# Patch-embedding convolutions, masked softmax-free attention and ternary feed-forward over image-text tokens

A Trainium2 kernel in raw Bass, and a series of changes to it. Each change is traced through the code, then its result is given.

The kernel takes 32 images as 16 pairs; in turn `it` it convolves pair `it` into tokens, runs attention for pair `it - 1` and starts the quantised feed-forward for pair `it - 2`, which ends in the next turn; a turn is spread over six slots. The 192 channels are split into an A part of 128 and a B part of 64, and the B parts of the two images share the 128 partitions. In each of five depthwise layers the vector engine accumulates the A taps into `accA`, while the scalar engine writes nine B products into `prod` and Pool sums them into `accB`; the tensor engine then multiplies both by the pointwise weights. Attention passes through 26 units per pair that alternate between the two `pT` buffers in PSUM: the tensor engine counts a filled unit in `at_full` and the scalar engine counts an emptied one in `at_act`. All order between engines comes from counting semaphores most of whose targets are computed from the pair, layer, unit and tile numbers.

## The inputs

The reference program's inputs, by name, type and shape:

~~~text
x: float32 [32, 3, 224, 224]
txt: float32 [32, 128, 192]
L0_tok_pl_w: float32 [192, 3, 16, 16]
L0_tok_pl_b: float32 [192]
L0_tok_pl_dw: float32 [192, 1, 3, 3]
L0_tok_pl_pw: float32 [192, 192, 1, 1]
L0_tok_pl_pwb: float32 [192]
L0_tok_pg_w1: float32 [192, 768, 1, 1]
L0_tok_pg_b1: float32 [192]
L0_tok_pg_dw: float32 [192, 1, 3, 3]
L0_tok_pg_pw: float32 [192, 192, 1, 1]
L0_tok_pg_pwb: float32 [192]
L0_tok_pg_w2: float32 [192, 192, 1, 1]
L0_tok_pg_b2: float32 [192]
L0_tok_alpha: float32 [1, 192, 1, 1]
L0_tok_f1_dw: float32 [192, 1, 3, 3]
L0_tok_f1_pw: float32 [192, 192, 1, 1]
L0_tok_f1_pwb: float32 [192]
L0_tok_f2_dw: float32 [192, 1, 3, 3]
L0_tok_f2_pw: float32 [192, 192, 1, 1]
L0_tok_f2_pwb: float32 [192]
L0_tok_f3_dw: float32 [192, 1, 3, 3]
L0_tok_f3_pw: float32 [192, 192, 1, 1]
L0_tok_f3_pwb: float32 [192]
L0_tok_ln_g: float32 [192]
L0_tok_ln_b: float32 [192]
L0_tok_cls: float32 [1, 1, 192]
L0_attn_qw1: float32 [192, 192]
L0_attn_qb1: float32 [192]
L0_attn_qw2: float32 [192, 192]
L0_attn_qb2: float32 [192]
L0_attn_kw1: float32 [192, 192]
L0_attn_kb1: float32 [192]
L0_attn_kw2: float32 [192, 192]
L0_attn_kb2: float32 [192]
L0_attn_vw1: float32 [192, 192]
L0_attn_vb1: float32 [192]
L0_attn_vw2: float32 [192, 192]
L0_attn_vb2: float32 [192]
L0_attn_ln_w: float32 [192]
L0_attn_ln_b: float32 [192]
L0_ffn_w_in: float32 [1024, 192]
L0_ffn_g_in: float32 [192]
L0_ffn_w_out: float32 [192, 512]
L0_ffn_g_out: float32 [512]
~~~

## The kernel

This version passes the check below. Parts that the changes do not touch are left out, as marked.

~~~python
import concourse.bass as bass
from concourse import mybir
from contextlib import ExitStack
F32 = mybir.dt.float32
BF16 = mybir.dt.bfloat16
ALU = mybir.AluOpType
ACT = mybir.ActivationFunctionType
AXX = mybir.AxisListType.X
P = 128
D = 192
DB = D - P
IMAGES, SIDE, PATCH, CHANNELS = 32, 14, 16, 3
PAIRS = IMAGES // 2
N_PATCH = SIDE * SIDE
N_TXT = 128
T = 1 + N_PATCH + N_TXT
TILES = 3
ROWS = [P, P, T - 2 * P]
K_EMBED = CHANNELS * PATCH * PATCH
KC = K_EMBED // P
HID = 512
SPAN = 64
SEAM = P + SPAN - 1
LN_EPS, RMS_EPS, Q_EPS = 1e-5, 1e-6, 1e-5
MAGIC = 12582912.0
TAPS = 9
B_SUMS = 5
PW_ = SIDE + 2
PAD_A = (2 * SIDE + 3) * PW_
PAD_B = PW_ * PW_
ROWS_A = 2 * SIDE + 1
IMG1 = (SIDE + 1) * SIDE
ACC_A = 1 + ROWS_A * SIDE
ACC_B = 1 + N_PATCH
VECTORS = ["pl_b", "pl_pwb", "pg_b1", "pg_pwb", "pg_b2", "alpha", "f1_pwb", "f2_pwb",
           "qb1", "kb1", "vb1", "qb2", "kb2"]
DWS = ["pg_dw", "pl_dw", "f1_dw", "f2_dw", "f3_dw"]
COLS = 2 * len(VECTORS) + 2 * TAPS * len(DWS)
BROADS = ["f3_pwb", "ln_g", "ln_b", "vb2", "attn_ln_w", "attn_ln_b", "g_in"]
SQUARES = ["pl_pw", "pg_pw", "pg_w2", "f1_pw", "f2_pw", "qw1", "kw1", "vw1", "qw2", "kw2"]
AA, B0A, B1A, AB0, AB1, BB = range(6)
U_XT, U_Q1, U_K1, U_V1, U_Q2, U_K2, U_V2, U_SC, U_Y = 0, 3, 6, 9, 12, 15, 18, 21, 23
UNITS = 26
EMB_BB, EMB_GA, EMB_LA = range(3)
EMBS = 3
G_, L_, F1_, F2_, F3_ = range(5)
PW_G, PW_W2, PW_L, PW_F1, PW_F2, PW_F3 = range(6)
PWS = 6
NT = 2 * TILES
F1_STEPS, S2_STEPS, WQ_STEPS, GATE_STEPS = 16, 6, 13, 8
SLOTS = 6
ENTRY = 4
def ffn_tile(s, lag):
    n = s - ENTRY - lag
    return (1, n + NT) if n < 0 else (0, n)
def first(pair):
    return isinstance(pair, int) and pair == 0
def build(nc, xt, txt, cls, squares, f3w, v2w, plw, w1w, haar, cols, broads, gout, win, wout, mask,
          ident, out):
    ctx = ExitStack()
    with ctx:
        def sb(name, shape, dt=F32):
            return ctx.enter_context(nc.sbuf_tensor(name, shape, dt))
        def sem(name):
            return ctx.enter_context(nc.semaphore(name))
# ... lines 66 to 83 left out
        c_ws = sb("c_ws", [P, 10])
        x_sb = sb("x_sb", [P, KC, 2 * N_PATCH])
        padA = [sb(f"padA{i}", [P, PAD_A]) for i in range(3)]
        padB = [sb(f"padB{i}", [P, PAD_B]) for i in range(3)]
        accA = [sb(f"accA{i}", [P, ACC_A]) for i in range(2)]
        accB = [sb(f"accB{i}", [P, ACC_B]) for i in range(2)]
        prod = sb("prod", [P, TAPS, N_PATCH])
        locA, locB = sb("locA", [P, 2 * N_PATCH]), sb("locB", [P, N_PATCH])
        mixA, mixB = sb("mixA", [P, 2 * N_PATCH]), sb("mixB", [P, N_PATCH])
        g2A, g2B = sb("g2A", [P, 2 * N_PATCH]), sb("g2B", [P, N_PATCH])
        z_tok = sb("z_tok", [P, 2, 2, D])
        st_tok = sb("st_tok", [P, 4, 6])
        mv_tok = sb("mv_tok", [P, 4, 2])
# ... lines 97 to 132 left out
        bank = [ctx.enter_context(nc.psum_tensor(f"bank{i}", [P, 512], F32)) for i in range(8)]
# ... lines 134 to 142 left out
        s_wq = sem("s_wq")
        s_fold = sem("s_fold")
        s_foldev = sem("s_foldev")
        x_loaded = sem("x_loaded")
        emb_full, emb_out = sem("emb_full"), sem("emb_out")
        dwA_tap = sem("dwA_tap")
        mul_act = sem("mul_act")
        dwB_sum = sem("dwB_sum")
        pw_full = sem("pw_full")
        g_act, glob_saved, loc_saved, f1_act = sem("g_act"), sem("glob_saved"), sem("loc_saved"), sem("f1_act")
        h_mixed, r_added = sem("h_mixed"), sem("r_added")
        z_step = sem("z_step")
        z_aff = sem("z_aff")
# ... lines 156 to 173 left out
        def colA(name):
            i = 2 * VECTORS.index(name)
            return c_col[:, i:i + 1]
        def colB(name, lo=0, hi=P):
            i = 2 * VECTORS.index(name) + 1
            return c_col[lo:hi, i:i + 1]
        def tapcol(layer, part, k):
            i = 2 * len(VECTORS) + (2 * layer + part) * TAPS + k
            return c_col[:, i:i + 1]
        def row(name, n=P):
            return c_row[0:n, BROADS.index(name), :]
        def inner_A(t, img):
            lo = (1 + img * (SIDE + 1)) * PW_
            return t[:, lo:lo + SIDE * PW_].rearrange("p (r c) -> p r c", c=PW_)[:, :, 1:1 + SIDE]
        def inner_B(t, lo=0, hi=P):
            return t[lo:hi, PW_:PW_ + SIDE * PW_].rearrange("p (r c) -> p r c", c=PW_)[:, :, 1:1 + SIDE]
        def grid(ap):
            return ap.rearrange("p (r c) -> p r c", c=SIDE)
        def tap_view(t, rows, k):
            lo = (k // 3) * PW_
            return t[:, lo:lo + rows * PW_].rearrange("p (r c) -> p r c", c=PW_)[:, :, k % 3:k % 3 + SIDE]
        def img_cols(ap, img):
            return ap[:, img * N_PATCH:(img + 1) * N_PATCH]
        def wide(ap, n):
            return ap.unsqueeze(1).to_broadcast([ap.shape[0], n, D])
        def tok_cols(t):
            return slice(t * P, t * P + ROWS[t])
        EARLY = [(t_haar[:], haar), (w_glob[:], w1w), (c_col[:], cols),
                 (w_emb[:, :, EMB_LA, :], plw[:, :, 0:P]), (w_emb[:, :, EMB_BB, 0:DB], plw[:, :, P:D])]
        CONSTS = [(w_sq[:], squares), (w_in32[:], win), (w_out32[:], wout), (c_row[:], broads),
                  (w_f3[:], f3w), (w_v2[:], v2w), (c_gout[:], gout), (c_mask[:], mask), (c_id[:], ident)]
        ALL_EARLY, ALL_CONSTS = 16 * len(EARLY), 16 * len(CONSTS)
        Y_UNITS = ((U_Y, ((0, 0), (0, 1))), (U_Y + 1, ((0, 2), (1, 2))), (U_Y + 2, ((1, 0), (1, 1))))
        CELLS = [(img, t, (P, ROWS[2])[t]) for img in range(2) for t in range(2)]
        FILL = [(t[:], 0.0) for t in (*padA, *padB, h_sb, y_sb, v_sb, sc2, mv_tok, mv_a, mv_y, mv_f, w_g)]
# ... lines 209 to 211 left out
        N_ZERO = len(FILL)
# ... lines 213 to 226 left out
            def load_x(pair):
                if not first(pair):
                    sp.wait_ge(emb_full, pair * EMBS)
                sp.dma_start(x_sb[:].rearrange("p k n -> p (k n)"), xt[pair]).then_inc(x_loaded, 16)
# ... lines 231 to 264 left out
        def _(pe):
# ... lines 266 to 275 left out
            def pointwise(i, srcA, srcB):
                square(i, [srcA[0], srcA[1], srcB], [img_cols(pA, 0), img_cols(pA, 1)], pB[:, 0:N_PATCH],
                       N_PATCH, pw_full)
            def acc_chunks(s):
                return ([accA[s][:, 1 + img * IMG1:1 + img * IMG1 + N_PATCH] for img in range(2)],
                        accB[s][:, 1:1 + N_PATCH])
            def embed_chunk(pair, m):
                if m == 0:
                    pe.wait_ge(x_loaded, pair * 16 + 16)
                if not (first(pair) and m == 0):
                    pe.wait_ge(emb_out, pair * EMBS + m)
                for k in range(KC):
                    last = mm(pE[:, 0:2 * N_PATCH], w_emb[:, k, m, :], x_sb[:, k, :], start=k == 0, stop=k == KC - 1)
                last.then_inc(emb_full, 1)
            def unit_free(a, u):
                if not (first(a) and u < 2):
                    pe.wait_ge(at_act, a * UNITS + u - 1)
            def took(a, u):
                pe.wait_ge(at_act, a * UNITS + u + 1)
            def mlp(a, i, u0, src):
                w = w_sq[:, i]
                for c in range(3):
                    dst = pT[(u0 + c) % 2][:, 0:T]
                    unit_free(a, u0 + c)
                    if c < 2:
                        mm(dst, w[:, AA, :], src[:, c, :], start=True, stop=False)
                        mm(dst, w[:, B0A + c, :], src[:, 2, :], start=False, stop=True).then_inc(at_full, 1)
                    else:
                        mm(dst, w[:, AB0, :], src[:, 0, :], start=True, stop=False)
                        mm(dst, w[:, AB1, :], src[:, 1, :], start=False, stop=False)
                        mm(dst, w[:, BB, :], src[:, 2, :], start=False, stop=True).then_inc(at_full, 1)
            def transposes(a):
                for t in range(TILES):
                    unit_free(a, U_XT + t)
                    pe.wait_ge(x_normed, a * TILES + t + 1)
                    n = ROWS[t]
                    for j, c in enumerate((0, 2, 1)):
                        last = nc.tensor.transpose(pT[(U_XT + t) % 2][:, c * P:c * P + n],
                                                   xh[0:n, t, j * P:(j + 1) * P], c_id[0:n, 0:n])
                    last.then_inc(at_full, 1)
            def values(a):
                for t in range(TILES):
# ... lines 318 to 321 left out
                    for img in range(2):
                        dst = pT[(U_V2 + t) % 2][0:n, img * D:(img + 1) * D]
                        mm(dst, hv[:, img, tok_cols(t)], w_v2[:, 0, :], start=True, stop=False)
                        last = mm(dst, hv[:, 2, tok_cols(t)], w_v2[:, 1 + img, :], start=False, stop=True)
                    last.then_inc(at_full, 1)
            def scores(a):
                took(a, U_K2 + 2)
                for img in range(2):
                    unit_free(a, U_SC + img)
                    at = 0
                    for t, n in ((0, SEAM), (1, P + ROWS[2]), (2, ROWS[2])):
                        dst = pT[(U_SC + img) % 2][0:ROWS[t], at:at + n]
                        q = slice(t * P, t * P + n)
                        mm(dst, k2[:, img, tok_cols(t)], q2[:, img, q], start=True, stop=False)
                        last = mm(dst, k2[:, 2, tok_cols(t)], q2[:, 2 + img, q], start=False, stop=True)
                        at += n
                    last.then_inc(at_full, 1)
            def mixed_values(a):
                pe.wait_ge(v_ready, a + 1)
                pe.wait_ge(sc_masked, (a + 1) * 3)
                n2 = ROWS[2]
                for u, parts in Y_UNITS:
                    unit_free(a, u)
                    for j, (img, t) in enumerate(parts):
                        dst = pT[u % 2][0:ROWS[t], j * D:(j + 1) * D]
                        if t == 0:
                            last = mm(dst, sc0[:, img, 0:P], v_sb[:, 0, img, :], start=True, stop=True)
                        elif t == 1:
                            mm(dst, sc1[:, img, 0:P], v_sb[:, 1, img, :], start=True, stop=False)
                            last = mm(dst, sc0[:, img, P:2 * P], v_sb[:, 0, img, :], start=False, stop=True)
                        else:
                            mm(dst, sc2[0:n2, img, :], v_sb[0:n2, 2, img, :], start=True, stop=False)
                            last = mm(dst, sc1[:, img, P:P + n2], v_sb[:, 1, img, :], start=False, stop=True)
                    last.then_inc(at_full, 1)
            def rounded_token_transposes(f, n):
                m = ROWS[n % TILES]
# ... lines 358 to 401 left out
            def turn(it, par, tok, attn, ffn, ffnp, embed):
                a = it - 1
                sq = SQUARES.index
                for s in range(SLOTS):
# ... lines 406 to 425 left out
                    if embed and s == 4:
                        embed_chunk(it + 1, EMB_BB)
                    if attn and s == 2:
                        mlp(a, sq("kw1"), U_K1, xT)
                    if tok and s < 5:
                        pe.wait_ge(dwA_tap, (it * 5 + s + 1) * TAPS)
                        pe.wait_ge(dwB_sum, (it * 5 + s + 1) * B_SUMS)
                        cA, cB = acc_chunks(s % 2)
                    if tok and s == 0:
                        if not first(it):
                            pe.wait_ge(z_step, (it - 1) * 4 + 1)
                        else:
                            pe.wait_ge(s_cst, ALL_CONSTS)
# ... lines 439 to 482 left out
        def _(act):
            go = nc.scalar.activation
            def embed_out(pair, m):
                act.wait_ge(emb_full, pair * EMBS + m + 1)
                if m == EMB_BB:
                    if not first(pair):
                        act.wait_ge(mul_act, ((pair - 1) * 5 + L_ + 1) * 2)
                    for img in range(2):
                        o = slice(img * DB, (img + 1) * DB)
                        go(inner_B(padB[0], o.start, o.stop), grid(img_cols(pE, img)[DB:P]), ACT.Gelu,
                           bias=colB("pg_b1", DB, P))
                        last = go(inner_B(padB[1], o.start, o.stop), grid(img_cols(pE, img)[0:DB]), ACT.Gelu,
                                  bias=colB("pl_b", 0, DB))
                else:
                    layer, name = (G_, "pg_b1") if m == EMB_GA else (L_, "pl_b")
                    if not first(pair):
                        act.wait_ge(dwA_tap, ((pair - 1) * 5 + layer + 1) * TAPS)
                    for img in range(2):
                        last = go(inner_A(padA[layer], img), grid(img_cols(pE, img)), ACT.Gelu, bias=colA(name))
                last.then_inc(emb_out, 1)
            def took(a, u):
                act.wait_ge(at_full, a * UNITS + u + 1)
            def mlp_out(a, u0, dst, name, func):
                for c in range(3):
                    took(a, u0 + c)
                    go(dst[:, c, :], pT[(u0 + c) % 2][:, 0:T], func,
                       bias=colA(name) if c < 2 else colB(name)).then_inc(at_act, 1)
            def transposed(a):
                for t in range(TILES):
                    took(a, U_XT + t)
                    src = pT[(U_XT + t) % 2][:, 0:3 * P].rearrange("p (c n) -> p c n", c=3)
                    go(xT[:, :, tok_cols(t)], src[:, :, 0:ROWS[t]], ACT.Copy).then_inc(at_act, 1)
            def values_out(a):
                for t in range(TILES):
                    took(a, U_V2 + t)
                    m = ROWS[t]
                    src = pT[(U_V2 + t) % 2][0:m, 0:2 * D].rearrange("p (i d) -> p i d", i=2)
                    go(v_sb[0:m, t, :, :], src, ACT.Copy).then_inc(at_act, 1)
            def queries_out(a):
                for c in range(3):
                    took(a, U_Q2 + c)
                    src = pT[(U_Q2 + c) % 2]
                    if c < 2:
                        last = go(q2[:, c, :], src[:, 0:T], ACT.Identity, bias=colA("qb2"))
                    else:
                        go(q2[0:DB, 2, :], src[0:DB, 0:T], ACT.Identity, bias=colB("qb2", 0, DB))
                        last = go(q2[DB:P, 3, :], src[DB:P, 0:T], ACT.Identity, bias=colB("qb2", DB, P))
                    last.then_inc(at_act, 1)
            def scores_out(a):
                n1, n2 = P + ROWS[2], ROWS[2]
                for img in range(2):
                    took(a, U_SC + img)
                    src = pT[(U_SC + img) % 2]
                    go(sc0[:, img, 0:SEAM], src[:, 0:SEAM], ACT.Copy)
                    go(sc1[:, img, :], src[:, SEAM:SEAM + n1], ACT.Copy)
                    go(sc2[0:n2, img, :], src[0:n2, SEAM + n1:SEAM + n1 + n2], ACT.Copy).then_inc(at_act, 1)
            def mixed_values_out(a):
                if not first(a):
                    act.wait_ge(y_scaled, a)
                    act.wait_ge(h2_ready, a)
                for u, parts in Y_UNITS:
                    took(a, u)
                    n = ROWS[parts[0][1]]
                    src = pT[u % 2][0:n, 0:2 * D].rearrange("p (j d) -> p j d", j=2)
                    lo, hi = (img * TILES + t for img, t in parts)
                    go(y_sb[0:n, lo:hi + 1:hi - lo, :], src, ACT.Copy).then_inc(at_act, 1)
            def products(it, s):
                if s <= L_:
                    act.wait_ge(emb_out, it * EMBS + 2)
                elif s == F1_:
                    act.wait_ge(h_mixed, it + 1)
                elif s == F2_:
                    act.wait_ge(f1_act, it + 1)
                else:
                    act.wait_ge(r_added, it + 1)
                if not (first(it) and s == G_):
                    act.wait_ge(dwB_sum, (it * 5 + s) * B_SUMS)
                for k in range(TAPS):
                    made = go(grid(prod[:, k, :]), tap_view(padB[min(s, 2)], SIDE, k), ACT.Copy,
                              scale=tapcol(s, 1, k))
                    if k in (3, TAPS - 1):
                        made.then_inc(mul_act, 1)
            def input_norm(a):
                act.wait_ge(rs_1, a * 2 + 2)
                if not first(a):
                    act.wait_ge(at_full, (a - 1) * UNITS + U_XT + 3)
                for t in range(TILES):
                    m = ROWS[t]
                    for n, at, lo, hi in ((t, 0, 0, D), (TILES + t, 2 * P, 0, P), (TILES + t, D, P, D)):
                        last = go(xh[0:m, t, at:at + hi - lo], h_sb[0:m, n, lo:hi], ACT.Identity,
                                  bias=nm_a[0:m, n:n + 1], scale=rs_a[0:m, n:n + 1])
                    last.then_inc(x_normed, 1)
            def output_norm(a, img):
                act.wait_ge(rs_o, a * 2 + 2)
                for n in range(img * TILES, (img + 1) * TILES):
                    m = ROWS[n % TILES]
                    last = go(y_sb[0:m, n, :], y_sb[0:m, n, :], ACT.Identity,
                              bias=nm_y[0:m, n:n + 1], scale=rs_y[0:m, n:n + 1])
                last.then_inc(y_normed, 1)
# ... lines 582 to 588 left out
            def round_tokens(f, par, tiles):
                act.wait_ge(f1s, (f + 1) * F1_STEPS)
                if not first(f):
                    act.wait_ge(f_tr1, f * NT)
                for n in tiles:
                    m = ROWS[n % TILES]
                    go(r1[0:m, n, 0:D], w_g[0:m, n, :], ACT.Copy, scale=sm[par][0:m, 8, n:n + 1],
                       bias=MAGIC).then_inc(r1_ready, 1)
            def round_hidden(f, n):
                m = ROWS[n % TILES]
                act.wait_ge(f_s2, (f * NT + n + 1) * S2_STEPS)
                go(r2[0:m, :], yg[0:m, :], ACT.Copy, scale=s2[0:m, 6:7], bias=MAGIC).then_inc(r2_ready, 1)
# ... lines 601 to 607 left out
            def rounded_tokens(f, n):
                m = ROWS[n % TILES]
                act.wait_ge(f_tr1, f * NT + n + 1)
                src = pGT[:, 0:2 * P].rearrange("p (c n) -> p c n", c=2)
                go(xq[:, :, 0:m], src[:, :, 0:m], ACT.Copy, bias=-MAGIC).then_inc(f_xq, 1)
            def gate_tanh(f, n, par):
                m = ROWS[n % TILES]
                act.wait_ge(f_in, f * NT + n + 1)
                go(th[0:m, :], pGT[0:m, :], ACT.Tanh, scale=sm[par][0:m, 9, n:n + 1]).then_inc(f_th, 1)
# ... lines 617 to 641 left out
            def loc_out(it):
                if not first(it):
                    act.wait_ge(r_added, it)
                act.wait_ge(pw_full, it * 2 * PWS + 2 * PW_L + 2)
                go(locA[:, :], pA[:, 0:2 * N_PATCH], ACT.Identity, bias=c_gate[:, 8:9])
                go(locB[:, :], pB[:, 0:N_PATCH], ACT.Identity, bias=c_gate[:, 9:10]).then_inc(loc_saved, 1)
            def f1_out(it):
                base = it * 2 * PWS
                act.wait_ge(pw_full, base + 2 * PW_F1 + 1)
                for img in range(2):
                    go(inner_A(padA[2], img), grid(img_cols(pA, img)), ACT.Relu, bias=colA("f1_pwb"))
                act.wait_ge(pw_full, base + 2 * PW_F1 + 2)
                go(inner_B(padB[2]), grid(pB[:, 0:N_PATCH]), ACT.Relu, bias=colB("f1_pwb")).then_inc(f1_act, 1)
            def turn(it, par, tok, attn, ffn, ffnp, embed):
                a = it - 1
                for s in range(SLOTS):
# ... lines 658 to 661 left out
                    if enters:
                        rounded_tokens(it - 2 - bi, ni)
                    if tok and s == F1_:
                        products(it, s)
                    if tok and s == F3_:
                        products(it, s)
                    if attn and s == 4:
                        scores_out(a)
                    if tok and s == 0:
                        embed_out(it, EMB_LA)
                    if attn and s == 3:
                        mlp_out(a, U_K2, k2, "kb2", ACT.Identity)
                    if enters:
                        gate_tanh(it - 2 - bi, ni, (par + bi) % 2)
# ... lines 676 to 708 left out
                    if attn and s == 1:
                        mlp_out(a, U_Q1, hq, "qb1", ACT.Gelu)
                    if ffn and s == 1:
                        output_norm(it - 2, 1)
                    if attn and s == 2:
                        queries_out(a)
                    if attn and s == 3:
                        values_out(a)
                    if ffn and s == ENTRY - 1:
                        round_tokens(it - 2, par, range(1))
                    if embed and s == 4:
                        embed_out(it + 1, EMB_BB)
                    if ffn and s == ENTRY:
                        round_tokens(it - 2, par, range(1, NT))
# ... lines 723 to 728 left out
            for n in range(KC):
                act.wait_ge(s_fold, n + 1)
                go(w_emb[:, n, EMB_GA, :], bank[n % 2][:, 0:P], ACT.Copy)
                go(w_emb[:, n, EMB_BB, DB:P], bank[n % 2][:, P:D], ACT.Copy).then_inc(s_foldev, 1)
            embed_out(0, EMB_BB)
            embed_out(0, EMB_GA)
# ... lines 735 to 737 left out
        def _(dve):
            v = nc.vector
            def hidden_round(j, f, n, par):
                m = ROWS[n % TILES]
                base = (f * NT + n) * S2_STEPS
                ss, e, c2, mx, mm_, inv, qs = (s2[0:m, j:j + 1] for j in range(7))
                if j == 0:
                    dve.wait_ge(f_yg, f * NT + n + 1)
                    if not (first(f) and n == 0):
                        dve.wait_ge(r2_ready, f * NT + n)
                    v.tensor_reduce(mx, yg[0:m, :], AXX, ALU.max, apply_absolute_value=True).then_inc(f_s2, 1)
                elif j == 1:
                    dve.wait_ge(rr_h, f * NT + n + 1)
                    v.tensor_scalar(c2, e, sm[par][0:m, 10, n:n + 1], None, ALU.mult).then_inc(f_s2, 1)
                elif j == 2:
                    dve.wait_ge(f_s2, base + 2)
                    v.tensor_scalar(mm_, mx, c2, Q_EPS, ALU.mult, ALU.max).then_inc(f_s2, 1)
                elif j == 3:
                    dve.wait_ge(f_s2, base + 3)
                    v.reciprocal(inv, mm_).then_inc(f_s2, 1)
                    v.tensor_scalar(dq2[n % 2][0:m, :], mm_, c_ws[0:m, 9:10], None, ALU.mult).then_inc(f_s2, 1)
                else:
                    dve.wait_ge(f_s2, base + 4)
                    v.tensor_scalar(qs, inv, 127.0, c2, ALU.mult, ALU.mult).then_inc(f_s2, 1)
            def depthwise(it, s, rounding):
                base = it * 2 * PWS
                if s == G_:
                    dve.wait_ge(emb_out, it * EMBS + 2)
                    if not first(it):
                        dve.wait_ge(z_step, (it - 1) * 4 + 1)
                        dve.wait_ge(pw_full, base)
                elif s == L_:
                    dve.wait_ge(emb_out, it * EMBS + 3)
                elif s == F1_:
                    dve.wait_ge(h_mixed, it + 1)
                    dve.wait_ge(pw_full, base + 2 * PW_G + 2)
                elif s == F2_:
                    dve.wait_ge(f1_act, it + 1)
                else:
                    dve.wait_ge(r_added, it + 1)
                layer = it * 5 + s
                pad, acc = padA[min(s, 2)], accA[s % 2][:, 1:1 + ROWS_A * SIDE]
                run = acc if s == L_ else pA[:, 0:ROWS_A * SIDE]
                for k in range(TAPS):
                    if k == 0:
                        v.tensor_scalar(grid(run), tap_view(pad, ROWS_A, k), tapcol(s, 0, k), None,
                                        ALU.mult).then_inc(dwA_tap, 1)
                    else:
                        dve.wait_ge(dwA_tap, layer * TAPS + k)
                        v.scalar_tensor_tensor(grid(acc if k == TAPS - 1 else run), tap_view(pad, ROWS_A, k),
                                               tapcol(s, 0, k), grid(run), ALU.mult, ALU.add).then_inc(dwA_tap, 1)
                    if k >= 4 and rounding:
                        hidden_round(k - 4, *rounding)
            def mix(it):
                dve.wait_ge(loc_saved, it + 1)
                for img in range(2):
                    v.scalar_tensor_tensor(inner_A(padA[2], img), grid(img_cols(pA, img)), c_gate[:, 4:5],
                                           grid(img_cols(mixA, img)), ALU.mult, ALU.add)
                v.scalar_tensor_tensor(inner_B(padB[2]), grid(pB[:, 0:N_PATCH]), c_gate[:, 5:6], grid(mixB[:, :]),
                                       ALU.mult, ALU.add).then_inc(h_mixed, 1)
            def add_loc(it):
                dve.wait_ge(pw_full, it * 2 * PWS + 2 * PW_F2 + 2)
                for img in range(2):
                    v.scalar_tensor_tensor(inner_A(padA[2], img), grid(img_cols(pA, img)), c_gate[:, 10:11],
                                           grid(img_cols(locA, img)), ALU.max, ALU.add)
                v.scalar_tensor_tensor(inner_B(padB[2]), grid(pB[:, 0:N_PATCH]), c_gate[:, 11:12], grid(locB[:, :]),
                                       ALU.max, ALU.add).then_inc(r_added, 1)
            def token_stats(it):
                if not first(it):
                    dve.wait_ge(tok_h, it * 2)
                for img, t, m in CELLS:
                    if t == 0:
                        dve.wait_ge(pw_full, it * 2 * PWS + 2 * PW_F3 + 1 + img)
                    last = v.tensor_tensor(z_tok[0:m, t, img, :], (pA, pB)[img][0:m, t * D:(t + 1) * D],
                                           row("f3_pwb", m), ALU.add)
# ... lines 813 to 823 left out
                v.tensor_scalar(nm_tok[:, :], mv_tok[:, :, 0], -1.0, None, ALU.mult)
                v.tensor_scalar(rs_tok[:, :], mv_tok[:, :, 1], LN_EPS, None, ALU.add).then_inc(z_step, 1)
            def input_stats(a):
                dve.wait_ge(tok_h, (a + 1) * 2)
# ... lines 828 to 837 left out
                    last = v.bn_aggr(mv_a[0:m, n, :], st_a[0:m, n, :])
                last.then_inc(ln1, 1)
                dve.wait_ge(ln1, a * 3 + 2)
                v.tensor_scalar(nm_a[:, :], mv_a[:, :, 0], -1.0, None, ALU.mult)
                v.tensor_scalar(rs_a[:, :], mv_a[:, :, 1], LN_EPS, None, ALU.add).then_inc(ln1, 1)
            def output_stats(a):
                dve.wait_ge(at_act, (a + 1) * UNITS)
                for n in range(NT):
                    m = ROWS[n % TILES]
                    last = v.bn_stats(st_y[0:m, n, :], y_sb[0:m, n, :])
                last.then_inc(a6, 1)
                dve.wait_ge(a6, a * 3 + 1)
                dve.sem_inc(stats_seen, 1)
                for n in range(NT):
                    m = ROWS[n % TILES]
                    last = v.bn_aggr(mv_y[0:m, n, :], st_y[0:m, n, :])
                last.then_inc(a6, 1)
                dve.wait_ge(a6, a * 3 + 2)
                v.tensor_scalar(nm_y[:, :], mv_y[:, :, 0], -1.0, None, ALU.mult)
                v.tensor_scalar(rs_y[:, :], mv_y[:, :, 1], LN_EPS, None, ALU.add).then_inc(a6, 1)
            def token_scale_0(f, par):
                base = f * F1_STEPS
                rs = sm[par][:, 0, :]
                dve.wait_ge(h2_ready, f + 1)
                for n in range(NT):
                    m = ROWS[n % TILES]
                    last = v.bn_stats(st_f[0:m, n, :], h2[par][0:m, n, :])
                last.then_inc(f1s, 1)
                dve.wait_ge(f1s, base + 1)
                dve.sem_inc(stats_seen, 1)
                for n in range(NT):
                    m = ROWS[n % TILES]
                    last = v.bn_aggr(mv_f[0:m, n, :], st_f[0:m, n, :])
                last.then_inc(f1s, 1)
                dve.wait_ge(f1s, base + 2)
                v.tensor_scalar(rs, mv_f[:, :, 1], LN_EPS, None, ALU.add).then_inc(f1s, 1)
# ... lines 874 to 894 left out
            def token_scale_3(f, par):
                rs, t1, ms, rr, c1, mx, mm_, inv, qs, hd, kk, ks = (sm[par][:, j, :] for j in range(12))
                count = [f * F1_STEPS + 8]
                def done(ins):
                    count[0] = count[0] + 1
                    ins.then_inc(f1s, 1)
                    dve.wait_ge(f1s, count[0])
                dve.wait_ge(rr_f, f + 1)
                done(v.tensor_tensor(c1, rs, rr, ALU.mult))
                done(v.tensor_tensor(t1, mx, c1, ALU.mult))
                done(v.tensor_scalar(mm_, t1, Q_EPS, None, ALU.max))
                done(v.reciprocal(inv, mm_))
                done(v.tensor_scalar(hd, mm_, c_ws[:, 8:9], None, ALU.mult))
                done(v.scalar_tensor_tensor(kk, hd, 2.0, hd, ALU.mult, ALU.mult))
                done(v.scalar_tensor_tensor(ks, kk, 1.0 / HID, kk, ALU.mult, ALU.mult))
                v.scalar_tensor_tensor(qs, inv, 127.0, c1, ALU.mult, ALU.mult).then_inc(f1s, 1)
            def hidden_steps(leaving, entering):
# ... lines 912 to 917 left out
                if leaving:
# ... lines 919 to 922 left out
                        dve.wait_ge(stored[no % 2], (fo * TILES + no // 2) * 16)
                    v.scalar_tensor_tensor(o_sb[no % 2][0:mo, :], pF[0:mo, 0:D], dq2[no % 2][0:mo, :],
                                           h2[po][0:mo, no, :], ALU.mult, ALU.add).then_inc(f_out, 1)
                if entering:
                    dve.wait_ge(f_y, (fi * NT + ni) * 2 + 1)
                    v.tensor_tensor(y_f[0:mi, :], ya[0:mi, :], pUP[0:mi, :], ALU.mult).then_inc(f_y, 1)
            def ternary_weights():
                dve.wait_ge(s_abs2, 1)
                steps = [0]
                def wdone(ins):
                    steps[0] += 1
                    ins.then_inc(s_wq, 1)
                    dve.wait_ge(s_wq, steps[0])
                wdone(v.tensor_copy(c_ws[:, 0:3], pGT[:, 0:3]))
                wdone(v.tensor_tensor(c_ws[:, 3:4], c_ws[:, 0:1], c_ws[:, 1:2], ALU.add))
                wdone(v.tensor_scalar(c_ws[:, 4:5], c_ws[:, 3:4], 1.0 / (2 * HID * D), Q_EPS, ALU.mult, ALU.max))
                wdone(v.tensor_scalar(c_ws[:, 5:6], c_ws[:, 2:3], 1.0 / (HID * D), Q_EPS, ALU.mult, ALU.max))
                wdone(v.reciprocal(c_ws[:, 6:8], c_ws[:, 4:6]))
                wdone(v.tensor_scalar(c_ws[:, 8:9], c_ws[:, 4:5], 1.0 / 254.0, None, ALU.mult))
                wdone(v.tensor_scalar(c_ws[:, 9:10], c_ws[:, 5:6], 1.0 / 127.0, None, ALU.mult))
                for w32, w16, sc in ((w_in32, w_in, 6), (w_out32, w_out, 7)):
                    wdone(v.tensor_scalar(w32[:], w32[:], c_ws[:, sc:sc + 1], MAGIC, ALU.mult, ALU.add))
                    wdone(v.tensor_scalar(w32[:], w32[:], MAGIC, 1.0, ALU.subtract, ALU.min))
                    wdone(v.tensor_scalar(w16[:], w32[:], -1.0, None, ALU.max))
                assert steps[0] == WQ_STEPS
            def turn(it, par, tok, attn, ffn, ffnp, embed):
                a = it - 1
                for s in range(SLOTS):
# ... lines 951 to 966 left out
                    if ffn and s == 0:
                        output_stats(it - 2)
                    if ffn and s == ENTRY - 2:
                        token_scale_0(it - 2, par)
                    if tok and s == 1:
                        mix(it)
                    if s == 2 and first(it):
                        ternary_weights()
                    if ffn and s == ENTRY - 1:
                        token_scale_3(it - 2, par)
                    if tok and s == 3:
                        add_loc(it)
            dve.wait_ge(s_zero, N_ZERO)
            al, pb_, b2, f2b = (2 * VECTORS.index(x) for x in ("alpha", "pl_pwb", "pg_b2", "f2_pwb"))
            gsteps = [1]
            def gdone(ins):
                gsteps[0] += 1
                ins.then_inc(s_gate, 1)
                dve.wait_ge(s_gate, gsteps[0])
# ... lines 986 to 996 left out
        def _(pool):
            g = nc.gpsimd
            def root(ap):
                m, n = ap.shape
                return g.tensor_tensor(ap, ap, c_mhalf[0:m, 0:n], ALU.pow)
            def hidden_scale(f, n):
                m = ROWS[n % TILES]
                pool.wait_ge(f_y, (f * NT + n + 1) * 2)
                if not (first(f) and n == 0):
                    pool.wait_ge(r2_ready, f * NT + n)
                g.tensor_tensor(yg[0:m, :], y_f[0:m, :], c_gout[0:m, :], ALU.mult).then_inc(f_yg, 1)
            def hidden_root(f, n):
                pool.wait_ge(f_e, f * NT + n + 1)
                root(s2[0:ROWS[n % TILES], 1:2]).then_inc(rr_h, 1)
            def sum_products(it, s):
                layer = it * 5 + s
                base = layer * B_SUMS
                pool.wait_ge(mul_act, layer * 2 + 1)
                g.tensor_tensor(prod[:, 0:2, :], prod[:, 0:2, :], prod[:, 2:4, :], ALU.add).then_inc(dwB_sum, 1)
                pool.wait_ge(mul_act, layer * 2 + 2)
                g.tensor_tensor(prod[:, 4:6, :], prod[:, 4:6, :], prod[:, 6:8, :], ALU.add).then_inc(dwB_sum, 1)
                pool.wait_ge(dwB_sum, base + 2)
                g.tensor_tensor(prod[:, 0:2, :], prod[:, 0:2, :], prod[:, 4:6, :], ALU.add).then_inc(dwB_sum, 1)
                pool.wait_ge(dwB_sum, base + 3)
                g.tensor_tensor(prod[:, 0, :], prod[:, 0, :], prod[:, 1, :], ALU.add).then_inc(dwB_sum, 1)
                if s == G_ and not first(it):
                    pool.wait_ge(pw_full, it * 2 * PWS)
                pool.wait_ge(dwB_sum, base + 4)
                g.tensor_tensor(accB[s % 2][:, 1:1 + N_PATCH], prod[:, 0, :], prod[:, TAPS - 1, :],
                                ALU.add).then_inc(dwB_sum, 1)
            def center(rs, nm, at, after):
                root(rs[:, :]).then_inc(after, 1)
                pool.wait_ge(after, at)
                g.tensor_tensor(nm[:, :], nm[:, :], rs[:, :], ALU.mult).then_inc(after, 1)
            def turn(it, par, tok, attn, ffn, ffnp, embed):
                a, f = it - 1, it - 2
                for s in range(SLOTS):
# ... lines 1034 to 1038 left out
                    if tok and s == 0:
                        sum_products(it, G_)
                        if first(it):
                            pool.wait_ge(s_cst, ALL_CONSTS)
                    if attn and s == 0:
                        pool.wait_ge(ln1, (a + 1) * 3)
                        center(rs_a, nm_a, a * 2 + 1, rs_1)
                    if tok and s == 0:
                        sum_products(it, L_)
                    if ffn and s == 1:
                        pool.wait_ge(a6, (f + 1) * 3)
                        center(rs_y, nm_y, f * 2 + 1, rs_o)
                    if ffn and s == 2:
                        pool.wait_ge(y_normed, (f + 1) * 2)
                        g.tensor_tensor(y_sb[:, :, :], y_sb[:, :, :], wide(row("attn_ln_w"), NT),
                                        ALU.mult).then_inc(y_scaled, 1)
                        pool.wait_ge(y_scaled, f + 1)
                        if ffnp:
                            pool.wait_ge(f_out, (f - 1) * NT + 1)
                        g.tensor_tensor(h2[par][:, :, :], y_sb[:, :, :], hb_sb[:, :, :],
                                        ALU.add).then_inc(h2_ready, 1)
                    if attn and s == 3:
                        pool.wait_ge(txt_loaded, (a + 1) * 64)
                        if ffn:
                            pool.wait_ge(h2_ready, f + 1)
                        g.tensor_tensor(hb_sb[:, :, :], h_sb[:, :, :], wide(row("attn_ln_b"), NT),
                                        ALU.add).then_inc(hb_done, 1)
                    if attn and s == 4:
                        pool.wait_ge(at_act, a * UNITS + U_SC + 2)
                        for sc, n in ((sc0[:, :, 0:SEAM], SEAM), (sc1[:, :, :], P + ROWS[2]), (sc2[:, :, :], ROWS[2])):
                            g.tensor_tensor(sc, sc, c_mask[:, 0:n].unsqueeze(1).to_broadcast([P, 2, n]),
                                            ALU.mult).then_inc(sc_masked, 1)
                    if attn and s == 4:
                        pool.wait_ge(at_act, a * UNITS + U_V2 + TILES)
                        vv = v_sb[:].rearrange("p t i d -> p (t i) d")
                        g.tensor_tensor(vv, vv, wide(row("vb2"), NT), ALU.add).then_inc(v_ready, 1)
                    if tok and s == 5:
                        pool.wait_ge(z_step, (it + 1) * 4)
                        center(rs_tok, nm_tok, it * 2 + 1, rs_z)
                    if ffn and s == ENTRY - 2:
                        pool.wait_ge(f1s, f * F1_STEPS + 3)
                        root(sm[par][:, 0, :]).then_inc(rs_f, 1)
                    if ffn and s == ENTRY - 1:
                        pool.wait_ge(f1s, f * F1_STEPS + 8)
                        root(sm[par][:, 3, :]).then_inc(rr_f, 1)
                    if (ffn, ffnp)[bi]:
                        hidden_scale(f - bi, ni)
                    if tok and s == 5:
                        pool.wait_ge(z_normed, it + 1)
                        if attn:
                            pool.wait_ge(x_normed, (a + 1) * TILES)
                            pool.wait_ge(hb_done, a + 1)
                        for t, m in ((0, P), (1, ROWS[2])):
                            g.tensor_tensor(z_tok[0:m, t, :, :], z_tok[0:m, t, :, :], wide(row("ln_g", m), 2),
                                            ALU.mult).then_inc(z_aff, 1)
                        for t, m in ((0, P), (1, ROWS[2])):
                            pool.wait_ge(z_aff, it * 2 + t + 1)
                            g.tensor_tensor(h_sb[0:m, t:t + TILES + 1:TILES, :], z_tok[0:m, t, :, :],
                                            wide(row("ln_b", m), 2), ALU.add).then_inc(tok_h, 1)
# ... lines 1098 to 1102 left out
def kernel(**inputs):
# ... lines 1104 to 1110 left out
    def chunks(w):
        return np.ascontiguousarray(np.moveaxis(w.reshape((-1, P) + w.shape[1:]), 0, 1))
# ... lines 1113 to 1122 left out
    def token_blocks(w):
        o = np.zeros((P, 3, D), np.float32)
        o[:, 0] = w[:P]
        o[:DB, 1] = w[P:]
        o[DB:, 2] = w[P:]
        return o
# ... lines 1129 to 1146 left out
    def put(i, j, val):
        cols[:, i:i + val.shape[1]] = val[:P]
        cols[:, j:j + val.shape[1]] = np.concatenate([val[P:], val[P:]])
# ... lines 1150 to 1170 left out
    for name, val in host.items():
        arrays[name] = np.ascontiguousarray(val)
        args[name] = nc.dram_tensor(name, arrays[name].shape, F32, kind="ExternalInput").ap()
    args["out"] = nc.dram_tensor("out", (IMAGES, T, D), F32, kind="ExternalOutput").ap()
# ... lines 1175 to 1178 left out
~~~

## The check

Each version is built for the chip and then run in the instruction-level simulator with its race detector on. The run must end, and the outputs must be finite and agree with the reference within bounds. A version can fail by a data race (a PSUM bank conflict among them), a semaphore race, a deadlock, NaN or inf, wrong values, a read of memory that it has not written, or a refusal by the build. The simulator fills memory that was never written with NaN and refuses most reads of bytes that still belong to an earlier tile.

## Change 1, to the kernel above

This one passes the check and is taken as given; a later change starts from it.

~~~diff
--- before.py
+++ after.py
@@ -926,6 +926,21 @@
                 if entering:
                     dve.wait_ge(f_y, (fi * NT + ni) * 2 + 1)
                     v.tensor_tensor(y_f[0:mi, :], ya[0:mi, :], pUP[0:mi, :], ALU.mult).then_inc(f_y, 1)
+            def values_out(a):
+                for t in range(TILES):
+                    dve.wait_ge(at_full, a * UNITS + U_V2 + t + 1)
+                    m = ROWS[t]
+                    src = pT[(U_V2 + t) % 2][0:m, 0:2 * D].rearrange("p (i d) -> p i d", i=2)
+                    v.tensor_tensor(v_sb[0:m, t, :, :], src, wide(row("vb2", m), 2), ALU.add).then_inc(v_ready, 1)
+            def scores_out(a):
+                n1, n2 = P + ROWS[2], ROWS[2]
+                for img in range(2):
+                    dve.wait_ge(at_full, a * UNITS + U_SC + img + 1)
+                    src = pT[(U_SC + img) % 2]
+                    v.tensor_tensor(sc0[:, img, 0:SEAM], src[:, 0:SEAM], c_mask[:, 0:SEAM], ALU.mult)
+                    v.tensor_tensor(sc1[:, img, :], src[:, SEAM:SEAM + n1], c_mask[:, 0:n1], ALU.mult)
+                    v.tensor_tensor(sc2[0:n2, img, :], src[0:n2, SEAM + n1:SEAM + n1 + n2], c_mask[0:n2, 0:n2],
+                                    ALU.mult).then_inc(sc_masked, 1)
             def ternary_weights():
                 dve.wait_ge(s_abs2, 1)
                 steps = [0]
~~~

## Change 2, on top of change 1

This one passes the check and is taken as given; a later change starts from it.

~~~diff
--- before.py
+++ after.py
@@ -41,6 +41,7 @@
 AA, B0A, B1A, AB0, AB1, BB = range(6)
 U_XT, U_Q1, U_K1, U_V1, U_Q2, U_K2, U_V2, U_SC, U_Y = 0, 3, 6, 9, 12, 15, 18, 21, 23
 UNITS = 26
+ACT_UNITS = 21
 EMB_BB, EMB_GA, EMB_LA = range(3)
 EMBS = 3
 G_, L_, F1_, F2_, F3_ = range(5)
@@ -287,11 +288,20 @@
                 for k in range(KC):
                     last = mm(pE[:, 0:2 * N_PATCH], w_emb[:, k, m, :], x_sb[:, k, :], start=k == 0, stop=k == KC - 1)
                 last.then_inc(emb_full, 1)
+            def took(a, u):
+                if u < U_V2:
+                    pe.wait_ge(at_act, a * ACT_UNITS + u + 1)
+                elif u < U_SC:
+                    pe.wait_ge(v_ready, a * TILES + u - U_V2 + 1)
+                elif u < U_Y:
+                    pe.wait_ge(sc_masked, a * 2 + u - U_SC + 1)
+                else:
+                    pe.wait_ge(at_act, a * ACT_UNITS + u - (UNITS - ACT_UNITS) + 1)
             def unit_free(a, u):
-                if not (first(a) and u < 2):
-                    pe.wait_ge(at_act, a * UNITS + u - 1)
-            def took(a, u):
-                pe.wait_ge(at_act, a * UNITS + u + 1)
+                if u >= 2:
+                    took(a, u - 2)
+                elif not first(a):
+                    took(a - 1, UNITS + u - 2)
             def mlp(a, i, u0, src):
                 w = w_sq[:, i]
                 for c in range(3):
@@ -337,8 +347,8 @@
                         at += n
                     last.then_inc(at_full, 1)
             def mixed_values(a):
-                pe.wait_ge(v_ready, a + 1)
-                pe.wait_ge(sc_masked, (a + 1) * 3)
+                pe.wait_ge(v_ready, (a + 1) * TILES)
+                pe.wait_ge(sc_masked, (a + 1) * 2)
                 n2 = ROWS[2]
                 for u, parts in Y_UNITS:
                     unit_free(a, u)
@@ -512,12 +522,6 @@
                     took(a, U_XT + t)
                     src = pT[(U_XT + t) % 2][:, 0:3 * P].rearrange("p (c n) -> p c n", c=3)
                     go(xT[:, :, tok_cols(t)], src[:, :, 0:ROWS[t]], ACT.Copy).then_inc(at_act, 1)
-            def values_out(a):
-                for t in range(TILES):
-                    took(a, U_V2 + t)
-                    m = ROWS[t]
-                    src = pT[(U_V2 + t) % 2][0:m, 0:2 * D].rearrange("p (i d) -> p i d", i=2)
-                    go(v_sb[0:m, t, :, :], src, ACT.Copy).then_inc(at_act, 1)
             def queries_out(a):
                 for c in range(3):
                     took(a, U_Q2 + c)
@@ -665,8 +669,6 @@
                         products(it, s)
                     if tok and s == F3_:
                         products(it, s)
-                    if attn and s == 4:
-                        scores_out(a)
                     if tok and s == 0:
                         embed_out(it, EMB_LA)
                     if attn and s == 3:
@@ -712,8 +714,6 @@
                         output_norm(it - 2, 1)
                     if attn and s == 2:
                         queries_out(a)
-                    if attn and s == 3:
-                        values_out(a)
                     if ffn and s == ENTRY - 1:
                         round_tokens(it - 2, par, range(1))
                     if embed and s == 4:
@@ -841,7 +841,7 @@
                 v.tensor_scalar(nm_a[:, :], mv_a[:, :, 0], -1.0, None, ALU.mult)
                 v.tensor_scalar(rs_a[:, :], mv_a[:, :, 1], LN_EPS, None, ALU.add).then_inc(ln1, 1)
             def output_stats(a):
-                dve.wait_ge(at_act, (a + 1) * UNITS)
+                dve.wait_ge(at_act, (a + 1) * ACT_UNITS)
                 for n in range(NT):
                     m = ROWS[n % TILES]
                     last = v.bn_stats(st_y[0:m, n, :], y_sb[0:m, n, :])
@@ -985,12 +985,16 @@
                         token_scale_0(it - 2, par)
                     if tok and s == 1:
                         mix(it)
+                    if attn and s == 4:
+                        scores_out(a)
                     if s == 2 and first(it):
                         ternary_weights()
                     if ffn and s == ENTRY - 1:
                         token_scale_3(it - 2, par)
                     if tok and s == 3:
                         add_loc(it)
+                    if attn and s == 3:
+                        values_out(a)
             dve.wait_ge(s_zero, N_ZERO)
             al, pb_, b2, f2b = (2 * VECTORS.index(x) for x in ("alpha", "pl_pwb", "pg_b2", "f2_pwb"))
             gsteps = [1]
@@ -1078,15 +1082,6 @@
                             pool.wait_ge(h2_ready, f + 1)
                         g.tensor_tensor(hb_sb[:, :, :], h_sb[:, :, :], wide(row("attn_ln_b"), NT),
                                         ALU.add).then_inc(hb_done, 1)
-                    if attn and s == 4:
-                        pool.wait_ge(at_act, a * UNITS + U_SC + 2)
-                        for sc, n in ((sc0[:, :, 0:SEAM], SEAM), (sc1[:, :, :], P + ROWS[2]), (sc2[:, :, :], ROWS[2])):
-                            g.tensor_tensor(sc, sc, c_mask[:, 0:n].unsqueeze(1).to_broadcast([P, 2, n]),
-                                            ALU.mult).then_inc(sc_masked, 1)
-                    if attn and s == 4:
-                        pool.wait_ge(at_act, a * UNITS + U_V2 + TILES)
-                        vv = v_sb[:].rearrange("p t i d -> p (t i) d")
-                        g.tensor_tensor(vv, vv, wide(row("vb2"), NT), ALU.add).then_inc(v_ready, 1)
                     if tok and s == 5:
                         pool.wait_ge(z_step, (it + 1) * 4)
                         center(rs_tok, nm_tok, it * 2 + 1, rs_z)
~~~

## Change 3, to the kernel above

~~~diff
--- before.py
+++ after.py
@@ -24,7 +24,9 @@
 LN_EPS, RMS_EPS, Q_EPS = 1e-5, 1e-6, 1e-5
 MAGIC = 12582912.0
 TAPS = 9
-B_SUMS = 5
+B_OWN = 4
+B_SUMS = 3
+B_INC = B_OWN + 1
 PW_ = SIDE + 2
 PAD_A = (2 * SIDE + 3) * PW_
 PAD_B = PW_ * PW_
@@ -87,7 +89,7 @@
         padB = [sb(f"padB{i}", [P, PAD_B]) for i in range(3)]
         accA = [sb(f"accA{i}", [P, ACC_A]) for i in range(2)]
         accB = [sb(f"accB{i}", [P, ACC_B]) for i in range(2)]
-        prod = sb("prod", [P, TAPS, N_PATCH])
+        prod = sb("prod", [P, TAPS - B_OWN, N_PATCH])
         locA, locB = sb("locA", [P, 2 * N_PATCH]), sb("locB", [P, N_PATCH])
         mixA, mixB = sb("mixA", [P, 2 * N_PATCH]), sb("mixB", [P, N_PATCH])
         g2A, g2B = sb("g2A", [P, 2 * N_PATCH]), sb("g2B", [P, N_PATCH])
@@ -146,6 +148,7 @@
         x_loaded = sem("x_loaded")
         emb_full, emb_out = sem("emb_full"), sem("emb_out")
         dwA_tap = sem("dwA_tap")
+        dwB_tap = sem("dwB_tap")
         mul_act = sem("mul_act")
         dwB_sum = sem("dwB_sum")
         pw_full = sem("pw_full")
@@ -486,7 +489,7 @@
                 act.wait_ge(emb_full, pair * EMBS + m + 1)
                 if m == EMB_BB:
                     if not first(pair):
-                        act.wait_ge(mul_act, ((pair - 1) * 5 + L_ + 1) * 2)
+                        act.wait_ge(dwB_tap, ((pair - 1) * 5 + L_ + 1) * B_INC)
                     for img in range(2):
                         o = slice(img * DB, (img + 1) * DB)
                         go(inner_B(padB[0], o.start, o.stop), grid(img_cols(pE, img)[DB:P]), ACT.Gelu,
@@ -556,12 +559,11 @@
                 else:
                     act.wait_ge(r_added, it + 1)
                 if not (first(it) and s == G_):
-                    act.wait_ge(dwB_sum, (it * 5 + s) * B_SUMS)
-                for k in range(TAPS):
-                    made = go(grid(prod[:, k, :]), tap_view(padB[min(s, 2)], SIDE, k), ACT.Copy,
+                    act.wait_ge(dwB_tap, (it * 5 + s) * B_INC)
+                for k in range(B_OWN, TAPS):
+                    last = go(grid(prod[:, k - B_OWN, :]), tap_view(padB[min(s, 2)], SIDE, k), ACT.Copy,
                               scale=tapcol(s, 1, k))
-                    if k in (3, TAPS - 1):
-                        made.then_inc(mul_act, 1)
+                last.then_inc(mul_act, 1)
             def input_norm(a):
                 act.wait_ge(rs_1, a * 2 + 2)
                 if not first(a):
@@ -778,16 +780,26 @@
                 layer = it * 5 + s
                 pad, acc = padA[min(s, 2)], accA[s % 2][:, 1:1 + ROWS_A * SIDE]
                 run = acc if s == L_ else pA[:, 0:ROWS_A * SIDE]
+                padb, accb = padB[min(s, 2)], accB[s % 2][:, 1:1 + N_PATCH]
                 for k in range(TAPS):
                     if k == 0:
                         v.tensor_scalar(grid(run), tap_view(pad, ROWS_A, k), tapcol(s, 0, k), None,
                                         ALU.mult).then_inc(dwA_tap, 1)
+                        v.tensor_scalar(grid(accb), tap_view(padb, SIDE, k), tapcol(s, 1, k), None,
+                                        ALU.mult).then_inc(dwB_tap, 1)
                     else:
                         dve.wait_ge(dwA_tap, layer * TAPS + k)
                         v.scalar_tensor_tensor(grid(acc if k == TAPS - 1 else run), tap_view(pad, ROWS_A, k),
                                                tapcol(s, 0, k), grid(run), ALU.mult, ALU.add).then_inc(dwA_tap, 1)
-                    if k >= 4 and rounding:
-                        hidden_round(k - 4, *rounding)
+                    if 0 < k < B_OWN:
+                        dve.wait_ge(dwB_tap, layer * B_INC + k)
+                        v.scalar_tensor_tensor(grid(accb), tap_view(padb, SIDE, k), tapcol(s, 1, k), grid(accb),
+                                               ALU.mult, ALU.add).then_inc(dwB_tap, 1)
+                    if k >= B_OWN and rounding:
+                        hidden_round(k - B_OWN, *rounding)
+                dve.wait_ge(dwB_tap, layer * B_INC + B_OWN)
+                dve.wait_ge(dwB_sum, (layer + 1) * B_SUMS)
+                v.tensor_tensor(accb, accb, prod[:, 0, :], ALU.add).then_inc(dwB_tap, 1)
             def mix(it):
                 dve.wait_ge(loc_saved, it + 1)
                 for img in range(2):
@@ -1010,20 +1022,12 @@
                 root(s2[0:ROWS[n % TILES], 1:2]).then_inc(rr_h, 1)
             def sum_products(it, s):
                 layer = it * 5 + s
-                base = layer * B_SUMS
-                pool.wait_ge(mul_act, layer * 2 + 1)
+                pool.wait_ge(mul_act, layer + 1)
                 g.tensor_tensor(prod[:, 0:2, :], prod[:, 0:2, :], prod[:, 2:4, :], ALU.add).then_inc(dwB_sum, 1)
-                pool.wait_ge(mul_act, layer * 2 + 2)
-                g.tensor_tensor(prod[:, 4:6, :], prod[:, 4:6, :], prod[:, 6:8, :], ALU.add).then_inc(dwB_sum, 1)
-                pool.wait_ge(dwB_sum, base + 2)
-                g.tensor_tensor(prod[:, 0:2, :], prod[:, 0:2, :], prod[:, 4:6, :], ALU.add).then_inc(dwB_sum, 1)
-                pool.wait_ge(dwB_sum, base + 3)
+                pool.wait_ge(dwB_sum, layer * B_SUMS + 1)
                 g.tensor_tensor(prod[:, 0, :], prod[:, 0, :], prod[:, 1, :], ALU.add).then_inc(dwB_sum, 1)
-                if s == G_ and not first(it):
-                    pool.wait_ge(pw_full, it * 2 * PWS)
-                pool.wait_ge(dwB_sum, base + 4)
-                g.tensor_tensor(accB[s % 2][:, 1:1 + N_PATCH], prod[:, 0, :], prod[:, TAPS - 1, :],
-                                ALU.add).then_inc(dwB_sum, 1)
+                pool.wait_ge(dwB_sum, layer * B_SUMS + 2)
+                g.tensor_tensor(prod[:, 0, :], prod[:, 0, :], prod[:, 4, :], ALU.add).then_inc(dwB_sum, 1)
             def center(rs, nm, at, after):
                 root(rs[:, :]).then_inc(after, 1)
                 pool.wait_ge(after, at)
~~~

The change gives four of the nine B-part taps to the vector engine, which accumulates them in accB and adds the sum of the other five from prod, counting in dwB_tap. Two things are to be checked: whether prod and padB keep their contents until their last reader in a layer has finished, and whether the tensor engine's wait before pointwise covers the last write to accB.

`prod` has TAPS - B_OWN = 5 planes, for taps 4 to 8. The scalar engine rewrites them after `act.wait_ge(dwB_tap, (it * 5 + s) * B_INC)`. The fifth increment of a layer is the vector engine's add of `prod[:, 0, :]`, which itself waits for all three Pool sums. `padB[0]` and `padB[1]` are refilled only after all five increments of layer `L_`. `f1_out` and `add_loc` refill `padB[2]` after pw_full of the layer that read it, and `mix` follows the vector engine's own last add of `F3_`. Both buffers hold.

The tensor engine takes `cA, cB = acc_chunks(s % 2)` behind two waits that the diff leaves alone, on `dwA_tap` and on `(it * 5 + s + 1) * B_SUMS` of `dwB_sum`. For layer 0 these are 9 and 3. The last write to accB is now `v.tensor_tensor(accb, accb, prod[:, 0, :], ALU.add)`. It is issued after the ninth A tap, waits for the same `dwB_sum` count of 3, and is counted only in `dwB_tap`.

Pool's third sum therefore releases the add and the matmul together. The matmul reads `accB[0]` with nothing ordering it behind the add, and it can find four taps instead of nine.

Verdict: it fails with a data race.

Result: the version failed with a data race.

~~~text
RaceCondition: Single-core race (core 0)
READ(accB0) without proper synchronization with prior op WRITE(accB0) which is DVE instruction #21, but this READ is only synchronized with DVE instructions through #20.
Prior Instruction I-4430 : DVE TensorTensor wait:S[dwB_sum]>=3 out=[dt.float32@accB0_set+1:[[197, 128], [1, 196]]] in=[dt.float32@accB0_set+1:[[197, 128], [1, 196]], dt.float32@prod_set:[[980, 128], [1, 196]]] op=AluOpType.add  update:S[dwB_tap]++1
Current Instruction I-404 :  PE Matmult out=[dt.float32@bank0_set:[[512, 128], [1, 196]]] in=[dt.float32@accB0_set+1:[[197, 128], [1, 196]], dt.float32@w_sq_set+896:[[7680, 128], [1, 128]]] start_tensor_calc=False stop_tensor_calc=True tile_size=(128, 128) tile_position=(0, 0) 
~~~

## Change 4, to the kernel above

~~~diff
--- before.py
+++ after.py
@@ -24,7 +24,9 @@
 LN_EPS, RMS_EPS, Q_EPS = 1e-5, 1e-6, 1e-5
 MAGIC = 12582912.0
 TAPS = 9
-B_SUMS = 5
+B_OWN = 4
+B_SUMS = 3
+B_INC = B_OWN + 1
 PW_ = SIDE + 2
 PAD_A = (2 * SIDE + 3) * PW_
 PAD_B = PW_ * PW_
@@ -87,7 +89,7 @@
         padB = [sb(f"padB{i}", [P, PAD_B]) for i in range(3)]
         accA = [sb(f"accA{i}", [P, ACC_A]) for i in range(2)]
         accB = [sb(f"accB{i}", [P, ACC_B]) for i in range(2)]
-        prod = sb("prod", [P, TAPS, N_PATCH])
+        prod = sb("prod", [P, TAPS - B_OWN, N_PATCH])
         locA, locB = sb("locA", [P, 2 * N_PATCH]), sb("locB", [P, N_PATCH])
         mixA, mixB = sb("mixA", [P, 2 * N_PATCH]), sb("mixB", [P, N_PATCH])
         g2A, g2B = sb("g2A", [P, 2 * N_PATCH]), sb("g2B", [P, N_PATCH])
@@ -146,6 +148,7 @@
         x_loaded = sem("x_loaded")
         emb_full, emb_out = sem("emb_full"), sem("emb_out")
         dwA_tap = sem("dwA_tap")
+        dwB_tap = sem("dwB_tap")
         mul_act = sem("mul_act")
         dwB_sum = sem("dwB_sum")
         pw_full = sem("pw_full")
@@ -429,7 +432,7 @@
                         mlp(a, sq("kw1"), U_K1, xT)
                     if tok and s < 5:
                         pe.wait_ge(dwA_tap, (it * 5 + s + 1) * TAPS)
-                        pe.wait_ge(dwB_sum, (it * 5 + s + 1) * B_SUMS)
+                        pe.wait_ge(dwB_tap, (it * 5 + s + 1) * B_INC)
                         cA, cB = acc_chunks(s % 2)
                     if tok and s == 0:
                         if not first(it):
@@ -486,7 +489,7 @@
                 act.wait_ge(emb_full, pair * EMBS + m + 1)
                 if m == EMB_BB:
                     if not first(pair):
-                        act.wait_ge(mul_act, ((pair - 1) * 5 + L_ + 1) * 2)
+                        act.wait_ge(dwB_tap, ((pair - 1) * 5 + L_ + 1) * B_INC)
                     for img in range(2):
                         o = slice(img * DB, (img + 1) * DB)
                         go(inner_B(padB[0], o.start, o.stop), grid(img_cols(pE, img)[DB:P]), ACT.Gelu,
@@ -556,12 +559,11 @@
                 else:
                     act.wait_ge(r_added, it + 1)
                 if not (first(it) and s == G_):
-                    act.wait_ge(dwB_sum, (it * 5 + s) * B_SUMS)
-                for k in range(TAPS):
-                    made = go(grid(prod[:, k, :]), tap_view(padB[min(s, 2)], SIDE, k), ACT.Copy,
+                    act.wait_ge(dwB_tap, (it * 5 + s) * B_INC)
+                for k in range(B_OWN, TAPS):
+                    last = go(grid(prod[:, k - B_OWN, :]), tap_view(padB[min(s, 2)], SIDE, k), ACT.Copy,
                               scale=tapcol(s, 1, k))
-                    if k in (3, TAPS - 1):
-                        made.then_inc(mul_act, 1)
+                last.then_inc(mul_act, 1)
             def input_norm(a):
                 act.wait_ge(rs_1, a * 2 + 2)
                 if not first(a):
@@ -778,16 +780,26 @@
                 layer = it * 5 + s
                 pad, acc = padA[min(s, 2)], accA[s % 2][:, 1:1 + ROWS_A * SIDE]
                 run = acc if s == L_ else pA[:, 0:ROWS_A * SIDE]
+                padb, accb = padB[min(s, 2)], accB[s % 2][:, 1:1 + N_PATCH]
                 for k in range(TAPS):
                     if k == 0:
                         v.tensor_scalar(grid(run), tap_view(pad, ROWS_A, k), tapcol(s, 0, k), None,
                                         ALU.mult).then_inc(dwA_tap, 1)
+                        v.tensor_scalar(grid(accb), tap_view(padb, SIDE, k), tapcol(s, 1, k), None,
+                                        ALU.mult).then_inc(dwB_tap, 1)
                     else:
                         dve.wait_ge(dwA_tap, layer * TAPS + k)
                         v.scalar_tensor_tensor(grid(acc if k == TAPS - 1 else run), tap_view(pad, ROWS_A, k),
                                                tapcol(s, 0, k), grid(run), ALU.mult, ALU.add).then_inc(dwA_tap, 1)
-                    if k >= 4 and rounding:
-                        hidden_round(k - 4, *rounding)
+                    if 0 < k < B_OWN:
+                        dve.wait_ge(dwB_tap, layer * B_INC + k)
+                        v.scalar_tensor_tensor(grid(accb), tap_view(padb, SIDE, k), tapcol(s, 1, k), grid(accb),
+                                               ALU.mult, ALU.add).then_inc(dwB_tap, 1)
+                    if k >= B_OWN and rounding:
+                        hidden_round(k - B_OWN, *rounding)
+                dve.wait_ge(dwB_tap, layer * B_INC + B_OWN)
+                dve.wait_ge(dwB_sum, (layer + 1) * B_SUMS)
+                v.tensor_tensor(accb, accb, prod[:, 0, :], ALU.add).then_inc(dwB_tap, 1)
             def mix(it):
                 dve.wait_ge(loc_saved, it + 1)
                 for img in range(2):
@@ -1010,20 +1022,12 @@
                 root(s2[0:ROWS[n % TILES], 1:2]).then_inc(rr_h, 1)
             def sum_products(it, s):
                 layer = it * 5 + s
-                base = layer * B_SUMS
-                pool.wait_ge(mul_act, layer * 2 + 1)
+                pool.wait_ge(mul_act, layer + 1)
                 g.tensor_tensor(prod[:, 0:2, :], prod[:, 0:2, :], prod[:, 2:4, :], ALU.add).then_inc(dwB_sum, 1)
-                pool.wait_ge(mul_act, layer * 2 + 2)
-                g.tensor_tensor(prod[:, 4:6, :], prod[:, 4:6, :], prod[:, 6:8, :], ALU.add).then_inc(dwB_sum, 1)
-                pool.wait_ge(dwB_sum, base + 2)
-                g.tensor_tensor(prod[:, 0:2, :], prod[:, 0:2, :], prod[:, 4:6, :], ALU.add).then_inc(dwB_sum, 1)
-                pool.wait_ge(dwB_sum, base + 3)
+                pool.wait_ge(dwB_sum, layer * B_SUMS + 1)
                 g.tensor_tensor(prod[:, 0, :], prod[:, 0, :], prod[:, 1, :], ALU.add).then_inc(dwB_sum, 1)
-                if s == G_ and not first(it):
-                    pool.wait_ge(pw_full, it * 2 * PWS)
-                pool.wait_ge(dwB_sum, base + 4)
-                g.tensor_tensor(accB[s % 2][:, 1:1 + N_PATCH], prod[:, 0, :], prod[:, TAPS - 1, :],
-                                ALU.add).then_inc(dwB_sum, 1)
+                pool.wait_ge(dwB_sum, layer * B_SUMS + 2)
+                g.tensor_tensor(prod[:, 0, :], prod[:, 0, :], prod[:, 4, :], ALU.add).then_inc(dwB_sum, 1)
             def center(rs, nm, at, after):
                 root(rs[:, :]).then_inc(after, 1)
                 pool.wait_ge(after, at)
~~~

The change gives four of the nine B-part taps to the vector engine, which finishes accB with the sum from prod, and the tensor engine waits on dwB_tap. Two things are to be checked: whether the tensor engine's dwB_tap count covers the last write to accB, and whether the tensor engine has finished reading accB[s % 2] before depthwise overwrites it with the first tap.

Each layer raises `dwB_tap` B_INC = 5 times: at k = 0, at k = 1, 2 and 3, and by `v.tensor_tensor(accb, accb, prod[:, 0, :], ALU.add)`. That add waits for the four earlier increments and for the third Pool sum. The tensor engine waits for `(it * 5 + s + 1) * B_INC`, which is 5 for layer 0, so its reads start after the add has completed.

`accB[0]` serves s = 0, 2 and 4, and `accB[1]` serves s = 1 and 3. pw_full rises 2 * PWS = 12 a turn. At `G_`, `dve.wait_ge(pw_full, base)` covers the previous turn's reads by `F3_` and `F2_`. `L_` comes behind it on the same engine, since its `dwA_tap` counts presuppose the nine of `G_`. `F1_` waits for base + 2, the reads of `G_`. `F2_` waits for `f1_act`, raised after base + 8, while `L_` ends at base + 6. `F3_` waits for `r_added`, raised after base + 10, while `F1_` ends at base + 8.

Matmuls complete in program order (the Trainium skill, "TensorE: Matmul & The Clock Gate"), so each count closes all earlier reads before a first tap lands.

Verdict: it passes the check.

Result: the version passed the check.

## Change 5, on top of change 2

~~~diff
--- before.py
+++ after.py
@@ -532,14 +532,6 @@
                         go(q2[0:DB, 2, :], src[0:DB, 0:T], ACT.Identity, bias=colB("qb2", 0, DB))
                         last = go(q2[DB:P, 3, :], src[DB:P, 0:T], ACT.Identity, bias=colB("qb2", DB, P))
                     last.then_inc(at_act, 1)
-            def scores_out(a):
-                n1, n2 = P + ROWS[2], ROWS[2]
-                for img in range(2):
-                    took(a, U_SC + img)
-                    src = pT[(U_SC + img) % 2]
-                    go(sc0[:, img, 0:SEAM], src[:, 0:SEAM], ACT.Copy)
-                    go(sc1[:, img, :], src[:, SEAM:SEAM + n1], ACT.Copy)
-                    go(sc2[0:n2, img, :], src[0:n2, SEAM + n1:SEAM + n1 + n2], ACT.Copy).then_inc(at_act, 1)
             def mixed_values_out(a):
                 if not first(a):
                     act.wait_ge(y_scaled, a)
@@ -986,6 +978,7 @@
                     if tok and s == 1:
                         mix(it)
                     if attn and s == 4:
+                        values_out(a)
                         scores_out(a)
                     if s == 2 and first(it):
                         ternary_weights()
~~~

The change deletes the scalar engine's scores_out and adds a call of values_out before scores_out in slot 4 of the vector engine's turn. Two things are to be checked: whether no call of the deleted scores_out remains, and whether v_ready rises by exactly TILES per attention pair, with every values_out read of pT finding the value unit it names.

The scalar turn's call at `s == 4` was already removed by the version it starts from. The `scores_out(a)` in slot 4 here stands in the vector program and resolves to the definition there, which waits with `dve.wait_ge(at_full, ...)`. The deletion is harmless.

`values_out(a)` runs in slot 3 and again in slot 4. For a = 0 the first pass reads units 18, 19 and 20 and lifts `v_ready` to 3. `unit_free(a, U_SC + img)` for img = 1 is `took(0, 20)`, a wait for `v_ready` 3, so the tensor engine may write unit 22 into pT[22 % 2] = pT[0]. The second pass starts at t = 0. It waits for `at_full` 19, which the first pass already saw, and reads pT[18 % 2], also pT[0]. The scores fill columns 0 to 456; the read takes 0 to 383. Neither wait names the other, so a matmul write and a vector read meet in one bank, which the hardware does not arbitrate (the Trainium skill, "PSUM — Partial Sum Buffer").

`v_ready` also rises by 6 per pair against TILES = 3, but that loosens waits only from pair 1 on, after this collision in pair 0.

Verdict: it fails with a data race.

Result: the version failed with a data race.

~~~text
PsumBankConflict: PSUM bank conflict (core 0): DVE READ(bank3) and the earlier PE WRITE(bank3) both use PSUM bank 3, partitions 0-31, and nothing orders them: the earlier instruction is PE instruction #195 and engine DVE is only synchronized with PE instructions through #183. Two engines may not access one 2048-byte PSUM bank within the same 32-partition quadrant at the same time, reads included and whether or not their bytes overlap (here partitions 0-68 on PE and 0-127 on DVE): the bank is one single-ported RAM per partition and the hardware does not arbitrate. On trn2 the NEFF runs to completion and NRT reports TRAINIUM_NC_ERROR_TYPE_PSUM_COLLISION (NRT_EXEC_COMPLETED_WITH_ERR, code 1004), a colliding read can return corrupted data and a colliding Activation or DVE write is mostly dropped; measured for every pairing of a PE write, an Activation read or write and a DVE read or write in one block, clean across quadrants and across banks. Order the two with a semaphore wait, or put them on different banks. (neuron-cc's scheduler fences such pairs, in a pass concourse does not run; Tile serializes the accesses to each PSUM bank.)
[cut]
~~~
